# A change to a kernel

A Trainium2 kernel in raw Bass. Each change is traced through the code before it is run; then its result is given, and at the end why.

## The inputs

From the reference program:

~~~python
kernel_name = 'mk_flamingo_gated_d2_seqx_r8_1e4a97'
~~~

The reference program's inputs, by name, type and shape:

~~~text
x: float32 [16, 256, 128]
ctx_1024: float32 [16, 64, 128]
mask_BxS2_if1: int32 [16, 64]
mask_BxS2_ik0: int32 [16, 64]
g_xattn: float32 [2]
g_ffn: float32 [2]
L0_xattn_Wq: float32 [128, 128]
L0_xattn_Wk: float32 [128, 128]
L0_xattn_Wv: float32 [128, 128]
L0_xattn_Wo: float32 [128, 128]
L0_ffn_wqkv: float32 [2, 128, 1536]
L0_ffn_q_scale: float32 [2, 64]
L0_ffn_k_scale: float32 [2, 64]
L0_ffn_wo: float32 [2, 512, 128]
L0_ffn_ln_g: float32 [2, 128]
L0_ffn_ln_b: float32 [2, 128]
L0_ffn_w1: float32 [2, 128, 682]
L0_ffn_b1: float32 [2, 682]
L0_ffn_w2: float32 [2, 341, 128]
L0_ffn_b2: float32 [2, 128]
L1_xattn_Wq: float32 [128, 128]
L1_xattn_bq: float32 [128]
L1_xattn_Wk: float32 [128, 128]
L1_xattn_bk: float32 [128]
L1_xattn_Wv: float32 [128, 128]
L1_xattn_bv: float32 [128]
L1_xattn_Wfc: float32 [128, 128]
L1_xattn_bfc: float32 [128]
L1_ffn_router_w: float32 [8, 128]
L1_ffn_w1: float32 [128, 1536]
L1_ffn_w2: float32 [1536, 128]
~~~

## The kernel

This version passes the check below. Parts that the changes do not touch are left out, as marked.

~~~python
from contextlib import ExitStack
import numpy as np
import concourse.bass as bass
from concourse import mybir
F32 = mybir.dt.float32
F32R = mybir.dt.float32r
BF16 = mybir.dt.bfloat16
I32 = mybir.dt.int32
U32 = mybir.dt.uint32
ALU = mybir.AluOpType
ACT = mybir.ActivationFunctionType
AX_X = mybir.AxisListType.X
P = 128
D = 128
B, S, SC = 16, 256, 64
T = B * S // P
UPS = S // P
XH, XD = 16, 8
XP = XH // 2
HALF = D // 2
LH, LD, WIN = 8, 64, 64
LP = LH // 2
INNER = LH * LD
QK_SCALE = 8
HID = 341
HCH = [128, 128, 85]
EW = [128] * 4 + [256] * 4
E = len(EW)
CH = sum(EW) // P
UNROLL = 4
AWAY = -2.0e38
LOCAL_AWAY = -1.0e24
PADDED = -1.0e38
def position_tables():
# ... lines 35 to 40 left out
    base = (half + f(0.4 * LD)) / f(1.4 * LD)
    power = (t - f(S // 2)) / f(WIN // 2)
    sc = np.power(base[None, :], power[:, None])
    sc = np.concatenate([sc, sc], -1).astype(f)
    cos, sin = np.cos(fr).astype(f), np.sin(fr).astype(f)
    sgn = np.concatenate([-np.ones(LD // 2, f), np.ones(LD // 2, f)])
    c = np.stack([cos * sc * f(QK_SCALE), cos / sc], 1)
    s = np.stack([sin * sc * sgn * f(QK_SCALE), sin / sc * sgn], 1)
    lay = lambda a: a.reshape(UPS, P, 2, LD).transpose(1, 0, 2, 3).reshape(P, -1).astype(f)
    return lay(c), lay(s)
def constants():
    f = np.float32
    p = np.arange(P)
    cos, sin = position_tables()
    own = (p[:, None] % HALF // XD == np.arange(XH // 2)[None, :]).astype(f)
    tri = np.zeros((P, P), f)
    tri[HALF, :] = 1
    tri[HALF + 1:, 0:WIN - 1] = np.eye(WIN - 1)
    k = np.arange(SC)
    causal = np.zeros((P, SC), f)
    causal[HALF + 1:] = np.where(k[None, :] > k[:SC - 1, None], AWAY, 0)
    half = (p[:, None] // SC == np.arange(2)[None, :]).astype(f)
    iota = np.broadcast_to(np.arange(E, dtype=f), (P, E))
    own_pad = own.copy()
    own_pad[HALF] = 1
    c32 = np.concatenate([np.eye(P, dtype=f), own, own_pad, half, iota, cos, sin, tri, causal], 1)
    x, q = p // WIN, p % WIN
    m = np.zeros((P, UPS, 2, WIN), f)
    k = np.arange(WIN)
    for u in range(UPS):
        for w in (2 * u, 2 * u + 1):
            for slot, kw in enumerate(local_keys(w)):
                rel = None if kw is None else k[None, :] + (kw - w) * WIN - q[:, None]
                bad = np.ones((P, WIN), bool) if rel is None else (rel > 0) | (rel < -WIN)
                m[:, u, slot] = np.where((x == w % 2)[:, None], np.where(bad, LOCAL_AWAY, 0), m[:, u, slot])
    c16 = np.concatenate([np.eye(P, dtype=f), m.reshape(P, -1)], 1)
    return np.ascontiguousarray(c32), np.ascontiguousarray(c16.astype(f))
def local_keys(w):
    return (w, w - 1 if w else None) if w % 2 == 0 else (w - 1, w)
def after(eng, sem, count):
    if count > 0:
        eng.wait_ge(sem, count)
def settle(eng, totals):
    for sem, count in totals:
        eng.wait_ge(sem, count)
class Shared:
    def __init__(self, nc, a, out, ctx):
        self.nc, self.a, self.out, self.ctx = nc, a, out, ctx
        def sb(name, cols, dt=F32, rows=P):
            return ctx.enter_context(nc.sbuf_tensor(name, [rows, cols], dt))
        self.x, self.y = sb("x", T * D), sb("y", T * D)
        self.c32 = sb("c32", a["c32"].shape[1])
        self.c16 = sb("c16", a["c16"].shape[1], BF16)
        c32, c16 = self.c32, self.c16
# ... lines 95 to 100 left out
        self.iota = c32[:, o:o + E]
        o += E
        self.cos_t, self.sin_t = c32[:, o:o + nt], c32[:, o + nt:o + 2 * nt]
        o += 2 * nt
        self.tri, self.causal = c32[:, o:o + P], c32[:, o + P:o + P + SC]
        self.ident16 = c16[:, 0:P]
        self.lmask = c16[:, P:].rearrange("p (u n) -> p u n", u=UPS)
        self.small = sb("small", 64)
        small = self.small
        self.neg_half, self.one = small[:, 0:1], small[:, 1:2]
        self.tg, self.graw = small[:, 2:6], small[:, 6:10]
        self.bq, self.bk, self.bvc = small[:, 10:12], small[:, 12:14], small[:, 14:15]
        self.wq = [sb(f"wq{l}", 2 * D) for l in range(2)]
# ... lines 114 to 126 left out
        self.s_aw, self.s_mw, self.s_ew = (ctx.enter_context(nc.semaphore(i)) for i in ("aw", "mw", "ew"))
        self.n_aw, self.n_mw = 16 * 8, 16 * 13
    def sem(self, name):
        return self.ctx.enter_context(self.nc.semaphore(name))
def tok(t, n):
    return t[:, D * n:D * n + D]
def col(v):
    return v.rearrange("(p o) -> p o", o=1)
def load_twice(eng, dst, src, signal):
    for e in range(2):
        eng.dma_start(dst.rearrange("p (i e c) -> p i e c", i=2, e=2)[:, :, e, :], src.rearrange("p (i c) -> p i c", i=2))\
            .then_inc(signal, 16)
def load_bias_twice(eng, dst, src, signal):
    for e in range(2):
        for i in range(2):
            eng.dma_start(dst[HALF * e:HALF * e + HALF, i:i + 1], col(src[HALF * i:HALF * i + HALF])).then_inc(signal, 16)
class Phase:
    def __init__(self, g, name):
        self.g, self.name = g, name
        self.mem, self.taken = ExitStack(), [{}, {}]
    def sb(self, label, cols, dt=F32, rows=P):
        return self.mem.enter_context(self.g.nc.sbuf_tensor(f"{self.name}_{label}", [rows, cols], dt))
    def many(self, label, n, cols, dt=F32):
        return [self.sb(f"{label}{i}", cols, dt) for i in range(n)]
    def bank(self, label, at, n=1):
        with ExitStack() as mem:
            if at:
                mem.enter_context(self.g.nc.psum_tensor(f"{self.name}_{label}_below", [P, 512 * at], F32))
            return mem.enter_context(self.g.nc.psum_tensor(f"{self.name}_{label}", [P, 512 * n], F32))
    def take(self, pe, l, label):
        for sem, count in self.taken[l][label]:
            pe.wait_ge(sem, count)
    def close(self):
        self.mem.close()
def load_attention_weights(eng, g, l, part):
    a, (i, j) = g.a, divmod(part - 2, 3)
    if part == 0:
        src, dst = a["L0_ffn_wqkv"][l], g.wqkv[:, :]
    elif part == 1:
        src, dst = a["L0_ffn_wo"][l].rearrange("(c p) d -> p c d", p=P), g.lwo[:, :].rearrange("p (c d) -> p c d", d=D)
    else:
        v, lo = a[("L0_ffn_q_scale", "L0_ffn_k_scale")[i]][l], (LD * i, 2 * LD + LD * i, 2 * LD + LD * i + LD // 2)[j]
        of = (slice(0, LD), slice(LD // 2, LD), slice(0, LD // 2))[j]
        src, dst = v[of].partition_broadcast(P), g.scl[:, lo:lo + of.stop - of.start]
    eng.dma_start(dst, src).then_inc(g.s_aw, 16)
def load_mlp_weights(sp, g, l):
    a, bias = g.a, g.a["L0_ffn_b1"][l]
    sp.dma_start(g.mw1[:, :], a["L0_ffn_w1"][l]).then_inc(g.s_mw, 16)
    sp.dma_start(g.vec[:, 0:1], col(a["L0_ffn_ln_g"][l])).then_inc(g.s_mw, 16)
    sp.dma_start(g.vec[:, 1:2], col(a["L0_ffn_ln_b"][l])).then_inc(g.s_mw, 16)
    for c, k in enumerate(HCH):
        sp.dma_start(g.mw2[0:k, D * c:D * c + D], a["L0_ffn_w2"][l][P * c:P * c + k, :]).then_inc(g.s_mw, 16)
        sp.dma_start(g.vec[0:k, 2 + c:3 + c], col(bias[P * c:P * c + k])).then_inc(g.s_mw, 16)
        sp.dma_start(g.vec[0:k, 5 + c:6 + c], col(bias[HID + P * c:HID + P * c + k])).then_inc(g.s_mw, 16)
    sp.dma_start(g.mw2[HCH[2]:HCH[2] + 1, 2 * D:3 * D], a["L0_ffn_b2"][l].rearrange("(o d) -> o d", o=1)).then_inc(g.s_mw, 16)
def load_expert_weights(sp, g):
    a = g.a
    sp.dma_start(g.w1[:, :], a["L1_ffn_w1"]).then_inc(g.s_ew, 16)
    sp.dma_start(g.rw[:, :], a["router_wT"]).then_inc(g.s_ew, 16)
    sp.dma_start(g.w2[:, :].rearrange("p (c d) -> p c d", d=D), a["L1_ffn_w2"].rearrange("(c p) d -> p c d", p=P))\
        .then_inc(g.s_ew, 16)
class Norm:
    def __init__(self, g, name):
        self.g = g
        self.s_st, self.s_rs, self.s_nm = (g.sem(f"{name}_{i}") for i in ("stats", "rstd", "norm"))
    def stats(self, v, k, t, src):
        after(v, self.s_nm, k - 1)
        v.bn_stats(t[:, 0:6], src).then_inc(self.s_st, 1)
        v.wait_ge(self.s_st, 2 * k + 1)
        v.bn_aggr(t[:, 6:8], t[:, 0:6]).then_inc(self.s_st, 1)
    def rstd(self, g, k, t):
        g.wait_ge(self.s_st, 2 * k + 2)
        after(g, self.s_nm, k - 1)
        g.tensor_scalar(t[:, 8:9], t[:, 7:8], 1e-5, None, ALU.add).then_inc(self.s_rs, 1)
        g.wait_ge(self.s_rs, 2 * k + 1)
        g.tensor_tensor(t[:, 9:10], t[:, 8:9], self.g.neg_half, ALU.pow).then_inc(self.s_rs, 1)
    def norm(self, v, k, t, dst, src):
        v.wait_ge(self.s_rs, 2 * k + 2)
        v.tensor_scalar(dst, src, t[:, 6:7], t[:, 9:10], ALU.subtract, ALU.mult).then_inc(self.s_nm, 1)
class Setup(Phase):
# ... lines 207 to 221 left out
        self.ps_a, self.ps_b, self.ps_c = self.bank("ps_a", 0, 2), self.bank("ps_b", 2, 2), self.bank("ps_c", 6, 2)
# ... lines 223 to 225 left out
    def totals(self):
        return [(self.s_key, 48), (self.s_val, 16), (self.s_id, 16), (self.s_tri, 16), (self.s_row0, 16), (self.s_row1, 16),
                (self.s_mc, 32), (self.s_g, 32), (self.s_val1, 16), (self.s_key1, 32), (self.s_bk, 80), (self.s_bq, 64), (self.s_rest, 32),
                (self.s_clear, 2), (self.s_tanh, 1), (self.s_c16, 1), (self.s_k, 4), (self.s_ks, 4), (self.s_kl, 4), (self.s_md, 4),
                (self.s_mk, 2), (self.s_km0, 2), (self.s_mr, 1), (self.s_vp, 4), (self.s_ve, 4), (self.s_vq, 4), (self.s_v1, 4)]
    def load_x(self, sp, i):
        lo, hi = self.x_parts[i:i + 2]
        sp.dma_start(self.g.x[:, D * lo:D * hi].rearrange("p (t d) -> p t d", d=D),
                     self.g.a["x"].rearrange("b (u p) d -> p (b u) d", p=P)[:, lo:hi, :]).then_inc(self.s_x[i], 16)
# ... lines 235 to 263 left out
    def product_k(self, pe, l, i):
        for j in range(2):
            at = slice(512 * j, 512 * j + 512)
            m = pe.matmul(self.ps_k[l][i][:, at], self.g.wk[l][:, P * i:P * i + P], self.ctxT[:, at], start=True, stop=True)
        m.then_inc(self.s_k, 1)
    def product_v(self, pe, l, q, ps):
        for i in range(4):
            b = 4 * q + i
            for lo, at, n in ((0, SC * b - SC, P),) if b else ((0, SC * (B - 1), SC), (SC, 0, SC)):
                m = pe.matmul(ps[lo:lo + n, D * i:D * i + D], self.ctxT[:, at:at + n], self.wv[l][:, :], start=True, stop=True)
        return m
# ... lines 275 to 297 left out
    def loads(self, act):
        g, a = self.g, self.g.a
        load_twice(act, g.wk[0][:, :], a["L0_xattn_WkT"], self.s_key)
        act.dma_start(self.wv[0][:, :], a["L0_xattn_WvT"]).then_inc(self.s_val, 16)
        load_twice(act, g.wq[0][:, :], a["L0_xattn_WqT"], self.s_wq[0])
    def copy_k(self, act, l, i):
        act.wait_ge(self.s_k, 2 * l + i + 1)
        act.activation(self.g.kT[l][:, B * SC * i:B * SC * i + B * SC], self.ps_k[l][i][:, :], ACT.Identity,
                       bias=self.g.bk[:, i:i + 1] if l else 0.0).then_inc(self.s_ks, 1)
        if not l:
            act.activation(self.g.kTm[0:HALF, B * SC * i:B * SC * i + B * SC], self.ps_k[l][i][0:HALF, :], ACT.Copy)\
                .then_inc(self.s_km0, 1)
    def scalar(self, act, l, s):
# ... lines 311 to 314 left out
        if s in (3, 4):
            for q in (2 * s - 6, 2 * s - 5):
                act.wait_ge(self.s_vq, q + 1)
                act.activation(g.vall[1][:, 512 * q:512 * q + 512], self.ps_v1[q], ACT.Copy).then_inc(self.s_v1, 1)
        if s == 2:
            act.wait_ge(self.s_bk, 80)
            for i in range(2):
                self.copy_k(act, 1, i)
        if s == 5:
            act.wait_ge(self.s_g, 32)
            act.activation(g.tg, g.graw, ACT.Tanh).then_inc(self.s_tanh, 1)
    def small_parts(self, v, l, i):
        v.wait_ge(self.s_ks, 2 * l + i + 1)
        low, src = self.g.kT[l][HALF:P, B * SC * i:B * SC * i + B * SC], self.ps_k[l][i][HALF:P, :]
        if l:
            v.scalar_tensor_tensor(out=low, in0=src, scalar=self.g.bk[HALF:P, i:i + 1], in1=low, op0=ALU.add, op1=ALU.subtract)\
                .then_inc(self.s_kl, 1)
        else:
            v.tensor_tensor(low, src, low, ALU.subtract).then_inc(self.s_kl, 1)
    def masked_v(self, v, q):
        g = self.g
        v.wait_ge(self.s_vp, q + 1)
        v.tensor_tensor(g.vall[0][:, 512 * q:512 * q + 512].rearrange("p (b d) -> p b d", d=D),
                        self.ps_v0[q].rearrange("p (b d) -> p b d", d=D),
                        self.maskw[:, 4 * q:4 * q + 4].unsqueeze(2).broadcast_to([P, 4, D]), ALU.mult).then_inc(self.s_ve, 1)
    def vector(self, v, l, s):
        g = self.g
        if s == -3:
            v.wait_ge(self.s_row0, 16)
            self.pad_row(v, 0)
            v.wait_ge(self.s_mc, 32)
            v.tensor_scalar(g.maskc[:, :], self.maskci[:, :], 0.0, None, ALU.not_equal).then_inc(self.s_md, 1)
            for rows, to, at in ((slice(SC, P), slice(0, B), slice(0, B)), (slice(0, SC), slice(1, B), slice(0, B - 1)),
                                 (slice(0, SC), slice(0, 1), slice(B - 1, B))):
                v.tensor_scalar(self.maskw[rows, to], self.maskci[rows, at], 0.0, None, ALU.not_equal).then_inc(self.s_md, 1)
        if s == 0:
            for i in range(2):
# ... lines 352 to 364 left out
    def pad_row(self, v, l):
        row = slice(HALF, HALF + 1)
        for i in range(2):
            v.tensor_scalar(self.g.kTm[row, B * SC * i:B * SC * i + B * SC], self.g.mask1[row, :] if l else self.maski[0][row, :], 0.0,
                            -1e10 * XD ** 0.5 if l else PADDED, ALU.is_equal, ALU.mult).then_inc(self.s_mk, 1)
# ... lines 370 to 375 left out
        c, wait = divmod(s - 2 * T - 8, 3)
# ... lines 377 to 390 left out
LAG = 8
class Cross(Phase):
# ... lines 393 to 405 left out
        self.on, self.onT = self.many("on", 2, D), self.many("onT", 2, D)
        self.st, self.stat = self.many("st", 4, 32), self.many("stat", 2, 2 * XH)
# ... lines 408 to 411 left out
    def rooted(self, l, n):
        return 3 * ((T + LAG) * l + n + 1)
    def sync(self, sp, l, s):
        if s == 0 and not l:
            for part in range(8):
                load_attention_weights(sp, self.g, 0, part)
            load_mlp_weights(sp, self.g, 0)
    def tensor(self, pe, l, s):
        g = self.g
        ps_s, ps_t, ps_x, ps_q, ps_o, ps_w = self.banks[l]
# ... lines 422 to 571 left out
        ps_s, _, _, ps_q, ps_o, ps_w = self.banks[l]
# ... lines 573 to 666 left out
    def gpsimd(self, p, l, s):
# ... lines 668 to 709 left out
        if 0 <= n < T:
# ... lines 711 to 729 left out
            p.wait_ge(self.s_kb, k + 1)
def load_shifted(sp, h, s_d, src, n, k):
    r = n % UNROLL
    sp.dma_start(h[r][:, 0:64], src[:, D * n:D * n + 64]).then_inc(s_d[r], 16)
    sp.dma_start(h[r][1:P, 64:D], src[0:P - 1, D * n + 64:D * n + D]).then_inc(s_d[r], 16)
    if n % 2:
        sp.dma_start(h[r][0:1, 64:D], src[P - 1:P, D * n - 64:D * n]).then_inc(s_d[r], 16)
def landed(k):
    return (48 if k % 2 else 32) * (k // UNROLL + 1)
class Local(Phase):
    def __init__(self, g):
        super().__init__(g, "a")
        self.mem = g.ctx
        self.s_tab, self.s_z, self.s_h, self.s_hc, self.s_vc, self.s_t, self.s_kc, self.s_s, self.s_en, self.s_et, self.s_o, \
            self.s_oc, self.s_y, self.s_yc, self.s_qk, self.s_v, self.s_sq, self.s_r, self.s_ss, self.s_n, self.s_hr, \
            self.s_wh, self.s_wr, self.s_nq, self.s_qc, self.s_mx, self.s_e, self.s_ec = (g.sem(f"a_{i}") for i in (
                "tab", "z", "h", "hc", "vc", "t", "kc", "s", "en", "et", "o", "oc", "y", "yc", "qk", "v", "sq", "r", "ss", "n",
                "hr", "wh", "wr", "nq", "qc", "mx", "e", "ec"))
        self.s_d, self.s_vx = [g.sem(f"a_d{i}") for i in range(UNROLL)], [g.sem(f"a_vx{i}") for i in range(2)]
        nt = UPS * 2 * LD
        self.rtab = self.sb("rtab", 2 * nt)
        self.h = self.many("h", UNROLL, D)
        self.hT, self.hTr = self.many("hT", UNROLL, D, F32R), self.many("hTr", UNROLL, D, F32R)
        self.wqh, self.wqr = self.sb("wqh", 3 * INNER, F32R), self.sb("wqr", 3 * INNER, F32R)
        self.sq = self.sb("sq", 2 * INNER)
        self.rot, self.rot2 = self.many("rot", 2, 2 * INNER), self.sb("rot2", 2 * INNER)
        self.stat = self.many("stat", UNROLL, 64)
# ... lines 757 to 760 left out
    def late(self):
        self.mem = ExitStack()
        self.qT = self.many("qT", 2, LP * P)
        self.kTr = self.many("kTr", 2, LP * S)
        self.vt, self.vx = self.many("vt", UNROLL, INNER), self.many("vx", 2, INNER)
        self.e, self.eT = self.many("e", 2, LP * 2 * P), self.many("eT", 2, LP * 2 * P)
        self.oT = self.many("oT", 2, INNER)
    def sync(self, sp, l, s):
# ... lines 769 to 771 left out
        if 0 <= n < T:
            k = T * l + n
            if l:
                sp.wait_ge(self.mlp.s_yc, n + 1)
            else:
                sp.wait_ge(self.cross.s_yn, n + 1)
            after(sp, self.s_h, k - UNROLL + 1)
            load_shifted(sp, self.h, self.s_d, self.g.y, n, k)
        if s == 16 and l:
            sp.wait_ge(self.mlp.s_y, T)
            sp.wait_ge(self.mlp.s_ac, 3 * T)
            load_mlp_weights(sp, self.g, 1)
        if s == 20 and l:
            load_expert_weights(sp, self.g)
    def project_h(self, pe, dst, n, lo):
        h, hr = self.hT[n % UNROLL], self.hTr[n % UNROLL]
        pe.matmul(dst, h[:, :], self.wqh[:, lo:lo + 512], start=True, stop=False)
        pe.matmul(dst, h[:, :], self.wqr[:, lo:lo + 512], start=False, stop=False)
        return pe.matmul(dst, hr[:, :], self.wqh[:, lo:lo + 512], start=False, stop=True)
    def scores(self, pe, ps_s, pair, e, x, u, b):
        rows, at = slice(LD * e, LD * e + LD), P * (LP * e + pair)
        ky = self.kTr[b % 2][rows, S * pair:S * pair + S].rearrange("p (w k) -> p w k", k=WIN)
        own, other = local_keys(2 * u + x)
        if other is None:
            ky = ky[:, own:own + 1, :].broadcast_to([LD, 2, WIN])
        elif other < own:
            ky = ky[:, other:own + 1, :][:, ::-1, :]
        else:
            ky = ky[:, own:other + 1, :]
        dst = ps_s[WIN * x:WIN * x + WIN, at:at + P].rearrange("p (w k) -> p w k", k=WIN)
        return pe.matmul(dst, self.qT[u][rows, P * pair + WIN * x:P * pair + WIN * x + WIN], ky, start=False, stop=(pair == LP - 1))
    def tensor(self, pe, l, s):
        g = self.g
        ps_qk, ps_t, ps_a, ps_b, ps_s = self.banks[l]
        end = T * l + T
        if s == 0:
            if not l:
                settle(pe, self.setup.totals())
            pe.wait_ge(self.s_wh, l + 1)
            pe.wait_ge(self.s_wr, l + 1)
        n = s - 4
        if 0 <= n < T:
# ... lines 814 to 816 left out
            if n == 0:
                self.take(pe, l, "b")
            self.project_h(pe, ps_b[:, :], n, 1024).then_inc(self.s_v, 1)
        n = s - 7
        if 0 <= n < T:
            k = T * l + n
            pe.wait_ge(self.s_oc, k + 1)
            after(pe, self.s_yc, k)
            pe.wait_ge(self.s_hc, min(k + 7, end))
            pe.wait_ge(self.s_hr, min(k + 7, end))
            for pair in range(LP):
                m = pe.matmul(ps_a[:, 0:D], self.oT[n % 2][:, P * pair:P * pair + P], g.lwo[:, D * pair:D * pair + D],
# ... lines 829 to 831 left out
        if 0 <= n < T:
            k, u, b = T * l + n, n % 2, n // 2
            pe.wait_ge(self.s_qc, k + 1)
            pe.wait_ge(self.s_kc, k + 1)
            after(pe, self.s_e, 8 * k)
            if n == 0:
                self.take(pe, l, "s")
            for e in range(2):
                pe.matmul(ps_s[:, 512 * e:512 * e + 512], g.ident16, g.lmask[:, u, :].unsqueeze(1).broadcast_to([P, LP, P]),
                          start=True, stop=False)
            for pair in range(LP):
                for e in range(2):
                    for x in range(2):
                        m = self.scores(pe, ps_s, pair, e, x, u, b)
            m.then_inc(self.s_s, 1)
        n = s - 1
        if 0 <= n < T:
# ... lines 849 to 853 left out
            if n == 0:
                self.take(pe, l, "qk")
            self.project_h(pe, ps_qk[:, 0:INNER], n, 0).then_inc(self.s_qk, 1)
        n = s - 3
        if 0 <= n < T:
            k = T * l + n
            pe.wait_ge(self.s_n, 4 * k + 4)
            pe.wait_ge(self.s_nq, k + 1)
            after(pe, self.s_ec, k - 2)
            after(pe, self.s_qc, k)
            after(pe, self.s_kc, k)
            if n == 0:
                self.take(pe, l, "t")
# ... lines 867 to 870 left out
        if 0 <= n < T:
            k = T * l + n
            pe.wait_ge(self.s_d[n % UNROLL], landed(k))
            after(pe, self.s_hc, k)
            after(pe, self.s_hr, k)
# ... lines 876 to 878 left out
            pe.transpose(ps_a[:, 0:P], self.h[n % UNROLL][:, :], g.ident).then_inc(self.s_h, 1)
        n = s - 6
        if 0 <= n < T:
            k, u, b = T * l + n, n % 2, n // 2
            pe.wait_ge(self.s_ec, k + 1)
            if u:
                pe.wait_ge(self.s_vx[0], k // 2 + 1)
                pe.wait_ge(self.s_vx[1], k // 2 + 1)
            pe.wait_ge(self.s_vc, min(k + 3, end))
            for pair in range(LP):
                for x in range(2):
                    vv = self.vx[b % 2] if 2 * u + x == 2 else self.vt[n % UNROLL]
                    for e in range(2):
                        at = P * (LP * e + pair) + WIN * x
                        m = pe.matmul(ps_b[LD * e:LD * e + LD, P * pair + WIN * x:P * pair + WIN * x + WIN],
                                      vv[:, P * pair + LD * e:P * pair + LD * e + LD],
                                      self.eT[u][:, at:at + WIN], start=True, stop=True)
            m.then_inc(self.s_o, 1)
        n = s - 5
        if 0 <= n < T:
            k = T * l + n
            pe.wait_ge(self.s_en, k + 1)
            pe.wait_ge(self.s_qc, min(k + 3, end))
            pe.wait_ge(self.s_kc, min(k + 3, end))
            for i in range(2 * LP):
                m = pe.transpose(ps_t[:, P * i:P * i + P], self.e[n % 2][:, P * i:P * i + P], g.ident)
            m.then_inc(self.s_et, 1)
        n = s - 1
        if 0 <= n < T:
            k = T * l + n
            after(pe, self.s_sq, 2 * k)
            after(pe, self.s_r, 4 * k)
            self.project_h(pe, ps_qk[:, INNER:], n, INNER).then_inc(self.s_qk, 1)
    def scalar(self, act, l, s):
        g = self.g
        ps_qk, ps_t, ps_a, ps_b, ps_s = self.banks[l]
        if s == -3:
            if not l:
                settle(act, self.setup.totals())
            act.wait_ge(g.s_aw, g.n_aw * (l + 1))
            act.activation(self.wqh[:, :], g.wqkv[:, :], ACT.Copy).then_inc(self.s_wh, 1)
        n = s - 4
        if 0 <= n < T:
            k, u, b = T * l + n, n % 2, n // 2
            rows = slice(0, WIN) if u else slice(WIN, P)
            act.wait_ge(self.s_v, k + 1)
            after(act, self.s_o, k - 2)
            act.activation(self.vx[b % 2][rows, :], ps_b[rows, :], ACT.Copy).then_inc(self.s_vx[u], 1)
            act.activation(self.vt[n % UNROLL][:, :], ps_b[:, :], ACT.Copy).then_inc(self.s_vc, 1)
        n = s - 1
        if 0 <= n < T:
            k = T * l + n
            act.wait_ge(self.s_qk, 2 * k + 1)
            after(act, self.s_ss, k)
            act.activation(self.sq[:, 0:INNER], ps_qk[:, 0:INNER], ACT.Square).then_inc(self.s_sq, 1)
        n = s - 3
        if 0 <= n < T:
            k, u, b = T * l + n, n % 2, n // 2
            act.wait_ge(self.s_t, k + 1)
            after(act, self.s_s, k - 2)
            act.activation(self.kTr[b % 2][:, :].rearrange("p (r t) -> p r t", t=S)[:, :, P * u:P * u + P],
                           ps_t[:, 512:1024].rearrange("p (r t) -> p r t", t=P), ACT.Copy).then_inc(self.s_kc, 1)
        n = s
        if 0 <= n < T:
            k = T * l + n
            act.wait_ge(self.s_h, k + 1)
            after(act, self.s_v, k - UNROLL + 1)
            act.activation(self.hT[n % UNROLL][:, :], ps_a[:, 0:P], ACT.Copy).then_inc(self.s_hc, 1)
        n = s - 4
        if 0 <= n < T:
            k, stat = T * l + n, self.stat[n % UNROLL]
            act.wait_ge(self.s_mx, 3 * k + 2)
            after(act, self.s_et, k - 1)
            for i in range(2 * LP):
                e, pair = divmod(i, LP)
                root = 48 + 2 * pair + e
                act.activation(self.e[n % 2][:, P * i:P * i + P], ps_s[:, P * i:P * i + P], ACT.Exp, bias=stat[:, 24 + i:25 + i],
                               scale=stat[:, root:root + 1], accum_out=stat[:, 8 + i:9 + i]).then_inc(self.s_e, 1)
        n = s - 1
        if 0 <= n < T:
            k = T * l + n
            act.wait_ge(self.s_qk, 2 * k + 2)
            after(act, self.s_ss, k)
            act.activation(self.sq[:, INNER:], ps_qk[:, INNER:], ACT.Square).then_inc(self.s_sq, 1)
        n = s - 5
        if 0 <= n < T:
            k = T * l + n
            act.wait_ge(self.s_et, k + 1)
            after(act, self.s_o, k - 1)
            act.activation(self.eT[n % 2][:, :], ps_t[:, :], ACT.Copy).then_inc(self.s_ec, 1)
    def rotate(self, v, ps_qk, n, k, i):
        nt, at, u = UPS * 2 * LD, slice(INNER * i, INNER * i + INNER), n % 2
        qk, out1, out2 = (t[:, at].rearrange("p (h d) -> p h d", d=LD) for t in (ps_qk, self.rot[u], self.rot2))
        lo = 2 * LD * u + LD * i
        cos_, sin_ = self.rtab[:, lo:lo + LD], self.rtab[:, nt + lo:nt + lo + LD]
        v.tensor_tensor(out1, qk, cos_.unsqueeze(1).broadcast_to([P, LH, LD]), ALU.mult).then_inc(self.s_r, 1)
        swapped = qk.rearrange("p h (o d) -> p h o d", o=2)[:, :, ::-1, :]
        v.tensor_tensor(out2.rearrange("p h (o d) -> p h o d", o=2), swapped,
                        sin_.rearrange("p (o d) -> p o d", o=2).unsqueeze(1).broadcast_to([P, LH, 2, LD // 2]), ALU.mult)\
            .then_inc(self.s_r, 1)
    def vector(self, v, l, s):
        g = self.g
        ps_qk, ps_t, ps_a, ps_b, ps_s = self.banks[l]
# ... lines 982 to 992 left out
        if s == -2:
            v.wait_ge(self.s_wh, l + 1)
            v.tensor_tensor(self.wqr[:, :], g.wqkv[:, :], self.wqh[:, :], ALU.subtract).then_inc(self.s_wr, 1)
        n = s - 5
        if 0 <= n < T:
            k, stat = T * l + n, self.stat[n % UNROLL]
            v.wait_ge(self.s_e, 8 * k + 8)
            v.reciprocal(stat[:, 16:24], stat[:, 8:16]).then_inc(self.s_mx, 1)
        n = s - 7
        if 0 <= n < T:
            v.wait_ge(self.s_y, T * l + n + 1)
            v.tensor_tensor(tok(g.y, n), ps_a[:, 0:D], tok(g.y, n), ALU.add).then_inc(self.s_yc, 1)
        n = s - 2
        if 0 <= n < T:
            k = T * l + n
            v.wait_ge(self.s_sq, 2 * k + 2)
            after(v, self.s_n, 4 * (k - 4) + 2)
            v.reduce_sum(self.stat[n % UNROLL][:, 32:48], self.sq[:, :].rearrange("p (h d) -> p h d", d=LD), axis=AX_X)\
                .then_inc(self.s_ss, 1)
        n = s - 4
        if 0 <= n < T:
            k, stat = T * l + n, self.stat[n % UNROLL]
            v.wait_ge(self.s_s, k + 1)
            after(v, self.s_en, k - 3)
            v.tensor_reduce(stat[:, 0:8], ps_s[:, :].rearrange("p (r k) -> p r k", k=P), AX_X, ALU.max, negate=True)\
                .then_inc(self.s_mx, 1)
            v.wait_ge(self.s_mx, 3 * k + 1)
            v.wait_ge(self.s_n, 4 * k + 2)
            v.tensor_tensor(stat[:, 24:32].rearrange("p (e r) -> p e r", e=2), stat[:, 0:8].rearrange("p (e r) -> p e r", e=2),
                            stat[:, 48:56].rearrange("p (r e) -> p e r", e=2), ALU.mult).then_inc(self.s_mx, 1)
        n = s - 3
        if 0 <= n < T:
            k = T * l + n
            v.wait_ge(self.s_t, k + 1)
            after(v, self.s_s, k - 1)
            v.tensor_copy(self.qT[n % 2][:, :], ps_t[:, 0:512]).then_inc(self.s_qc, 1)
        n = s - 2
        if 0 <= n < T:
            k = T * l + n
            v.wait_ge(self.s_sq, 2 * k + 2)
            after(v, self.s_t, k - 1)
            after(v, self.s_n, 4 * (k - 1) + 3)
            self.rotate(v, ps_qk, n, k, 1)
        n = s - 6
        if 0 <= n < T:
            k = T * l + n
            v.wait_ge(self.s_o, k + 1)
            after(v, self.s_y, k - 1)
            v.tensor_copy(self.oT[n % 2][:, :], ps_b[:, :]).then_inc(self.s_oc, 1)
        n = s
        if 0 <= n < T:
# ... lines 1044 to 1048 left out
        if 0 <= n < T:
            k = T * l + n
            v.wait_ge(self.s_sq, 2 * k + 1)
            after(v, self.s_t, k - 1)
            after(v, self.s_nq, k)
            self.rotate(v, ps_qk, n, k, 0)
        n = s - 1
        if 0 <= n < T:
            k, r = T * l + n, self.rot[n % 2][:, 0:INNER]
            v.wait_ge(self.s_r, 4 * k + 2)
            v.tensor_tensor(r, r, self.rot2[:, 0:INNER], ALU.add).then_inc(self.s_nq, 1)
    def clear(self, p):
        for t in self.h[::UPS]:
            p.memset(t[0:1, 64:D], 0.0).then_inc(self.s_z, 1)
        p.wait_ge(self.s_z, 2)
    def gpsimd(self, p, l, s):
        g = self.g
        if s == -3 and not l:
            settle(p, self.setup.totals())
            self.clear(p)
            self.mlp.clear(p)
        n = s - 5
        if 0 <= n < T:
            k = T * l + n
            p.wait_ge(self.s_mx, 3 * k + 3)
            e3 = self.e[n % 2][:, :].rearrange("p (r k) -> p r k", k=P)
            p.tensor_tensor(e3, e3, self.stat[n % UNROLL][:, 16:24].unsqueeze(2).broadcast_to([P, 8, P]), ALU.mult)\
                .then_inc(self.s_en, 1)
        n = s - 2
        if 0 <= n < T:
            k, t = T * l + n, self.stat[n % UNROLL]
            r = self.rot[n % 2][:, INNER:]
            p.wait_ge(self.s_ss, k + 1)
            p.tensor_scalar(t[:, 32:48], t[:, 32:48], 1e-24, None, ALU.max).then_inc(self.s_n, 1)
            p.wait_ge(self.s_n, 4 * k + 1)
            after(p, self.s_e, 8 * (k - 3))
            p.tensor_tensor(t[:, 48:64], t[:, 32:48], g.neg_half.broadcast_to([P, 16]), ALU.pow).then_inc(self.s_n, 1)
            p.wait_ge(self.s_r, 4 * k + 4)
            p.tensor_tensor(r, r, self.rot2[:, INNER:], ALU.add).then_inc(self.s_n, 1)
        n = s - 2
        if 0 <= n < T:
            k, t = T * l + n, self.stat[n % UNROLL]
            p.wait_ge(self.s_n, 4 * k + 3)
            r = self.rot[n % 2][:, INNER:].rearrange("p (h d) -> p h d", d=LD)
            p.tensor_tensor(r, r, t[:, 56:64].unsqueeze(2).broadcast_to([P, LH, LD]), ALU.mult).then_inc(self.s_n, 1)
class Mlp(Phase):
    def __init__(self, g):
        super().__init__(g, "f")
        self.mem = g.ctx
        self.s_z, self.s_t, self.s_hc, self.s_g, self.s_a, self.s_y, self.s_yc, self.s_gl, self.s_ac, self.s_up = (
            g.sem(f"f_{i}") for i in ("z", "t", "hc", "g", "a", "y", "yc", "gl", "ac", "up"))
        self.s_d = [g.sem(f"f_d{i}") for i in range(UNROLL)]
# ... lines 1101 to 1108 left out
    def sync(self, sp, l, s):
        if s == 0 and not l:
            sp.wait_ge(self.s_z, 2)
        n = s
        if 0 <= n < T:
            k = T * l + n
            sp.wait_ge(self.local.s_yc, k + 1)
            after(sp, self.ln.s_nm, k - UNROLL + 1)
            load_shifted(sp, self.h, self.s_d, self.g.y, n, k)
# ... lines 1118 to 1228 left out
    def clear(self, p):
        for t in self.h[::UPS]:
            p.memset(t[0:1, 64:D], 0.0).then_inc(self.s_z, 1)
        p.wait_ge(self.s_z, 2)
        for t in self.act:
            p.memset(t[64:P, 2 * P:3 * P], 1.0).then_inc(self.s_z, 1)
        p.wait_ge(self.s_z, 4)
    def gpsimd(self, p, l, s):
        n = s - 2
        if 0 <= n < T:
            self.ln.rstd(p, T * l + n, self.st[n % 2])
        if l and 13 <= s < 17:
            self.experts.low(p, s - 13)
class Experts(Phase):
# ... lines 1243 to 1253 left out
        self.probs, self.ri = self.sb("rt", 8 * 64), self.many("ri", 2, E, U32)
        own = self.sb("up", CH * 512)
        self.up = [[(g.y if c < 8 else g.vall[0])[:, 512 * (c % 8):512 * (c % 8) + 512] for c in range(CH)],
                   [own[:, 512 * c:512 * c + 512] for c in range(CH)]]
# ... lines 1258 to 1261 left out
    def results(self, n):
        return self.ps_z if n > T - 4 and n % 2 else self.ps_y
    def rt(self, n):
        return self.probs[:, 64 * (n % 8):64 * (n % 8) + 64]
    def sync(self, sp, l, s):
        g = self.g
        n = s - 8
        if 0 <= n < T:
            sp.wait_ge(self.s_up, n + 1)
            sp.dma_start(g.out.rearrange("b s d -> (b s) d")[P * n:P * n + P, :], tok(g.x, n)).then_inc(self.s_out, 16)
        if n == T - 1:
            sp.wait_ge(self.s_out, 16 * T)
    def rounded(self, act, i):
        at = slice(CH * P // 4 * i, CH * P // 4 * i + CH * P // 4)
        if i == 0:
            act.wait_ge(self.g.s_ew, 48)
        act.activation(self.w1h[:, at], self.g.w1[:, at], ACT.Copy).then_inc(self.s_wh, 1)
    def low(self, p, i):
        at = slice(CH * P // 4 * i, CH * P // 4 * i + CH * P // 4)
        p.wait_ge(self.s_wh, i + 1)
        p.tensor_tensor(self.w1l[:, at], self.g.w1[:, at], self.w1h[:, at], ALU.subtract).then_inc(self.s_wl, 1)
# ... lines 1283 to 1365 left out
        rt, t, ti = self.rt(n), self.rt(i), self.ri[i % 2]
# ... lines 1367 to 1411 left out
    def gpsimd(self, p, l, s):
# ... lines 1413 to 1417 left out
        if 0 <= n < T:
# ... lines 1419 to 1425 left out
            p.wait_ge(self.s_comb, 4 * n + 3)
            p.tensor_tensor(t[:, 40:48], t[:, 24:32], t[:, 32:40], ALU.add).then_inc(self.s_comb, 1)
def build(nc, a, out):
    with ExitStack() as ctx:
# ... lines 1430 to 1434 left out
        local, mlp = Local(g), Mlp(g)
# ... lines 1436 to 1440 left out
        cross.mlp, local.cross, local.mlp, mlp.local, mlp.experts, experts.cross = mlp, cross, mlp, local, experts, cross
        cross.taken[0] = {"x": [], "q": [], "s": [(setup.s_ve, 4)], "t": [(setup.s_v1, 2)],
                          "o": [(setup.s_v1, 3)], "w": [(setup.s_v1, 4)]}
        local.taken[0] = {"a": [(cross.s_hc, T)], "qk": [(cross.s_sm, 2 * T)], "t": [(cross.s_tc, T)],
                          "b": [(cross.s_qc, T), (cross.s_qr, T)],
                          "s": [(cross.s_oc, T), (cross.s_on, 2 * T), (cross.s_nc, T), (cross.s_up, T)]}
        for l in range(2):
            k = T * (l + 1)
            mlp.taken[l] = {"x": [(local.s_sq, 2 * k), (local.s_r, 4 * k)], "g": [(local.s_e, 8 * k)],
                            "a": [(local.s_ec, k), (local.s_qc, k), (local.s_kc, k)],
                            "y": [(local.s_yc, k), (local.s_oc, k), (local.s_vc, k)] + [(s, k // 2) for s in local.s_vx]}
        local.taken[1] = {"qk": [(mlp.s_gl, 3 * T)], "a": [(mlp.s_hc, T)], "b": [(mlp.s_hc, T)], "t": [(mlp.s_ac, 3 * T)],
                          "s": [(mlp.s_yc, T)]}
        cross.taken[1] = {"x": [(mlp.s_hc, 2 * T)], "q": [(mlp.s_hc, 2 * T)], "s": [(mlp.s_gl, 6 * T)], "t": [(mlp.s_ac, 6 * T)],
                          "o": [(mlp.s_yc, 2 * T)], "w": [(mlp.s_yc, 2 * T)]}
        experts.taken[0] = {"x": [(cross.s_hc, 2 * T)], "r": [(cross.s_qc, 2 * T), (cross.s_qr, 2 * T)],
                            "h": [(cross.s_sm, 4 * T), (cross.s_oc, 2 * T), (cross.s_on, 4 * T)], "y": [(cross.s_tc, 2 * T)]}
# ... lines 1458 to 1463 left out
        def turn(step):
            live = [x for x in stages if x[2] - 15 <= step]
            for j in (0, 3, 5):
                if stages[j + 2][2] - 3 <= step < stages[j + 2][2] + 8:
                    return live
            return reversed(stages)
        block = ctx.enter_context(nc.Block())
        @block.sync
        def _(sp):
            for step in steps:
                for stage, l, start in turn(step):
                    stage.sync(sp, l, step - start)
        @block.tensor
        def _(pe):
            for step in steps:
                for stage, l, start in turn(step):
                    stage.tensor(pe, l, step - start)
        @block.scalar
        def _(act):
            setup.loads(act)
            for step in steps:
                for stage, l, start in turn(step):
                    stage.scalar(act, l, step - start)
        @block.vector
        def _(v):
            for step in steps:
                for stage, l, start in turn(step):
                    stage.vector(v, l, step - start)
        @block.gpsimd
        def _(p):
            for step in steps:
                for stage, l, start in turn(step):
                    stage.gpsimd(p, l, step - start)
_AS_IS = ["x", "mask_BxS2_if1", "mask_BxS2_ik0", "g_xattn", "g_ffn", "L0_ffn_wqkv", "L0_ffn_q_scale", "L0_ffn_k_scale",
          "L0_ffn_wo", "L0_ffn_ln_g", "L0_ffn_ln_b", "L0_ffn_w1", "L0_ffn_b1", "L0_ffn_w2", "L0_ffn_b2", "L1_xattn_bq",
          "L1_xattn_bk", "L1_xattn_bv", "L1_xattn_bfc", "L1_ffn_w1", "L1_ffn_w2"]
_TRANSPOSED = {"L0_xattn_WqT": "L0_xattn_Wq", "L0_xattn_WkT": "L0_xattn_Wk", "L0_xattn_WvT": "L0_xattn_Wv",
               "L0_xattn_WoT": "L0_xattn_Wo", "L1_xattn_WqT": "L1_xattn_Wq", "L1_xattn_WkT": "L1_xattn_Wk",
               "L1_xattn_WvT": "L1_xattn_Wv", "L1_xattn_WfcT": "L1_xattn_Wfc", "router_wT": "L1_ffn_router_w"}
def kernel(**inputs):
# ... lines 1504 to 1512 left out
    for name, v in arrays.items():
        key = f"in_{name}_dram"
        sent[key] = v
        args[name] = nc.dram_tensor(key, v.shape, mybir.dt.from_np(v.dtype), kind="ExternalInput").ap()
    out = nc.dram_tensor("out_0_dram", (B, S, D), F32, kind="ExternalOutput").ap()
# ... lines 1518 to 1521 left out
~~~

## The check

Each version is built for the chip and then run in the instruction-level simulator with its race detector on. The run must end, and the outputs must be finite and agree with the reference within bounds. A version can fail by a data race, a semaphore race, a deadlock, NaN or inf, wrong values, a read of memory that it has not written, or a refusal by the build. The simulator fills memory that was never written with NaN and refuses most reads of bytes that still belong to an earlier tile.

## Change 1, to the kernel above

~~~diff
--- before.py
+++ after.py
@@ -22,6 +22,8 @@
 LP = LH // 2
 INNER = LH * LD
 QK_SCALE = 8
+ROOT_SHIFT = 16
+NORM_CAP = 2.0 ** 48
 HID = 341
 HCH = [128, 128, 85]
 EW = [128] * 4 + [256] * 4
@@ -44,8 +46,9 @@
     sc = np.concatenate([sc, sc], -1).astype(f)
     cos, sin = np.cos(fr).astype(f), np.sin(fr).astype(f)
     sgn = np.concatenate([-np.ones(LD // 2, f), np.ones(LD // 2, f)])
-    c = np.stack([cos * sc * f(QK_SCALE), cos / sc], 1)
-    s = np.stack([sin * sc * sgn * f(QK_SCALE), sin / sc * sgn], 1)
+    up = f(2.0 ** (ROOT_SHIFT // 2))
+    c = np.stack([cos * sc * f(QK_SCALE), cos / sc], 1) * up
+    s = np.stack([sin * sc * sgn * f(QK_SCALE), sin / sc * sgn], 1) * up
     lay = lambda a: a.reshape(UPS, P, 2, LD).transpose(1, 0, 2, 3).reshape(P, -1).astype(f)
     return lay(c), lay(s)
 def constants():
@@ -64,15 +67,15 @@
     own_pad = own.copy()
     own_pad[HALF] = 1
     c32 = np.concatenate([np.eye(P, dtype=f), own, own_pad, half, iota, cos, sin, tri, causal], 1)
-    x, q = p // WIN, p % WIN
-    m = np.zeros((P, UPS, 2, WIN), f)
+    q = p % WIN
+    m = np.zeros((P, UPS, 2, 2, WIN), f)
     k = np.arange(WIN)
     for u in range(UPS):
         for w in (2 * u, 2 * u + 1):
             for slot, kw in enumerate(local_keys(w)):
                 rel = None if kw is None else k[None, :] + (kw - w) * WIN - q[:, None]
                 bad = np.ones((P, WIN), bool) if rel is None else (rel > 0) | (rel < -WIN)
-                m[:, u, slot] = np.where((x == w % 2)[:, None], np.where(bad, LOCAL_AWAY, 0), m[:, u, slot])
+                m[:, u, w % 2, slot] = np.where(bad, LOCAL_AWAY, 0)
     c16 = np.concatenate([np.eye(P, dtype=f), m.reshape(P, -1)], 1)
     return np.ascontiguousarray(c32), np.ascontiguousarray(c16.astype(f))
 def local_keys(w):
@@ -104,7 +107,7 @@
         o += 2 * nt
         self.tri, self.causal = c32[:, o:o + P], c32[:, o + P:o + P + SC]
         self.ident16 = c16[:, 0:P]
-        self.lmask = c16[:, P:].rearrange("p (u n) -> p u n", u=UPS)
+        self.lmask = c16[:, P:].rearrange("p (u x n) -> p u x n", u=UPS, x=2)
         self.small = sb("small", 64)
         small = self.small
         self.neg_half, self.one = small[:, 0:1], small[:, 1:2]
@@ -323,6 +326,7 @@
         if s == 5:
             act.wait_ge(self.s_g, 32)
             act.activation(g.tg, g.graw, ACT.Tanh).then_inc(self.s_tanh, 1)
+            act.preload_act_table_set("natural_log_exp_and_others")
     def small_parts(self, v, l, i):
         v.wait_ge(self.s_ks, 2 * l + i + 1)
         low, src = self.g.kT[l][HALF:P, B * SC * i:B * SC * i + B * SC], self.ps_k[l][i][HALF:P, :]
@@ -742,10 +746,10 @@
         self.mem = g.ctx
         self.s_tab, self.s_z, self.s_h, self.s_hc, self.s_vc, self.s_t, self.s_kc, self.s_s, self.s_en, self.s_et, self.s_o, \
             self.s_oc, self.s_y, self.s_yc, self.s_qk, self.s_v, self.s_sq, self.s_r, self.s_ss, self.s_n, self.s_hr, \
-            self.s_wh, self.s_wr, self.s_nq, self.s_qc, self.s_mx, self.s_e, self.s_ec = (g.sem(f"a_{i}") for i in (
+            self.s_wh, self.s_wr, self.s_nq, self.s_qc, self.s_mx, self.s_e, self.s_ec, self.s_rt = (g.sem(f"a_{i}") for i in (
                 "tab", "z", "h", "hc", "vc", "t", "kc", "s", "en", "et", "o", "oc", "y", "yc", "qk", "v", "sq", "r", "ss", "n",
-                "hr", "wh", "wr", "nq", "qc", "mx", "e", "ec"))
-        self.s_d, self.s_vx = [g.sem(f"a_d{i}") for i in range(UNROLL)], [g.sem(f"a_vx{i}") for i in range(2)]
+                "hr", "wh", "wr", "nq", "qc", "mx", "e", "ec", "rt"))
+        self.s_d, self.s_vx = [g.sem(f"a_d{i}") for i in range(UNROLL)], [g.sem(f"a_vx{i}") for i in range(4)]
         nt = UPS * 2 * LD
         self.rtab = self.sb("rtab", 2 * nt)
         self.h = self.many("h", UNROLL, D)
@@ -777,6 +781,13 @@
                 sp.wait_ge(self.cross.s_yn, n + 1)
             after(sp, self.s_h, k - UNROLL + 1)
             load_shifted(sp, self.h, self.s_d, self.g.y, n, k)
+        n = s - 4
+        if 0 <= n < T:
+            k, u, b = T * l + n, n % 2, n // 2
+            rows = slice(0, WIN) if u else slice(WIN, P)
+            sp.wait_ge(self.s_vc, k + 1)
+            after(sp, self.s_o, k - 2 - u)
+            sp.dma_start(self.vx[b % 2][rows, :], self.vt[n % UNROLL][rows, :]).then_inc(self.s_vx[2 * (b % 2) + u], 16)
         if s == 16 and l:
             sp.wait_ge(self.mlp.s_y, T)
             sp.wait_ge(self.mlp.s_ac, 3 * T)
@@ -837,8 +848,10 @@
             if n == 0:
                 self.take(pe, l, "s")
             for e in range(2):
-                pe.matmul(ps_s[:, 512 * e:512 * e + 512], g.ident16, g.lmask[:, u, :].unsqueeze(1).broadcast_to([P, LP, P]),
-                          start=True, stop=False)
+                for x in range(2):
+                    quarter = slice(LD * e, LD * e + LD)
+                    pe.matmul(ps_s[WIN * x:WIN * x + WIN, 512 * e:512 * e + 512], g.ident16[quarter, quarter],
+                              g.lmask[quarter, u, x, :].unsqueeze(1).broadcast_to([LD, LP, P]), start=True, stop=False)
             for pair in range(LP):
                 for e in range(2):
                     for x in range(2):
@@ -857,7 +870,7 @@
         n = s - 3
         if 0 <= n < T:
             k = T * l + n
-            pe.wait_ge(self.s_n, 4 * k + 4)
+            pe.wait_ge(self.s_n, 2 * k + 2)
             pe.wait_ge(self.s_nq, k + 1)
             after(pe, self.s_ec, k - 2)
             after(pe, self.s_qc, k)
@@ -882,8 +895,8 @@
             k, u, b = T * l + n, n % 2, n // 2
             pe.wait_ge(self.s_ec, k + 1)
             if u:
-                pe.wait_ge(self.s_vx[0], k // 2 + 1)
-                pe.wait_ge(self.s_vx[1], k // 2 + 1)
+                pe.wait_ge(self.s_vx[2 * (b % 2)], 16 * (k // 4 + 1))
+                pe.wait_ge(self.s_vx[2 * (b % 2) + 1], 16 * (k // 4 + 1))
             pe.wait_ge(self.s_vc, min(k + 3, end))
             for pair in range(LP):
                 for x in range(2):
@@ -919,18 +932,28 @@
             act.activation(self.wqh[:, :], g.wqkv[:, :], ACT.Copy).then_inc(self.s_wh, 1)
         n = s - 4
         if 0 <= n < T:
-            k, u, b = T * l + n, n % 2, n // 2
-            rows = slice(0, WIN) if u else slice(WIN, P)
+            k = T * l + n
             act.wait_ge(self.s_v, k + 1)
             after(act, self.s_o, k - 2)
-            act.activation(self.vx[b % 2][rows, :], ps_b[rows, :], ACT.Copy).then_inc(self.s_vx[u], 1)
             act.activation(self.vt[n % UNROLL][:, :], ps_b[:, :], ACT.Copy).then_inc(self.s_vc, 1)
+        n = s - 2
+        if 0 <= n < T:
+            k, t = T * l + n, self.stat[n % UNROLL]
+            if l and n == 0:
+                act.preload_act_table_set("natural_log_exp_and_others")
+            act.wait_ge(self.s_ss, 2 * k + 2)
+            act.activation(t[:, 32:48], t[:, 32:48], ACT.Ln, scale=2.0 ** ROOT_SHIFT).then_inc(self.s_rt, 1)
         n = s - 1
         if 0 <= n < T:
             k = T * l + n
             act.wait_ge(self.s_qk, 2 * k + 1)
-            after(act, self.s_ss, k)
+            after(act, self.s_ss, 2 * k - 1)
             act.activation(self.sq[:, 0:INNER], ps_qk[:, 0:INNER], ACT.Square).then_inc(self.s_sq, 1)
+        n = s - 2
+        if 0 <= n < T:
+            k, t = T * l + n, self.stat[n % UNROLL]
+            act.wait_ge(self.s_rt, 2 * k + 1)
+            act.activation(t[:, 48:64], t[:, 32:48], ACT.Exp, scale=-0.5).then_inc(self.s_rt, 1)
         n = s - 3
         if 0 <= n < T:
             k, u, b = T * l + n, n % 2, n // 2
@@ -958,7 +981,7 @@
         if 0 <= n < T:
             k = T * l + n
             act.wait_ge(self.s_qk, 2 * k + 2)
-            after(act, self.s_ss, k)
+            after(act, self.s_ss, 2 * k - 1)
             act.activation(self.sq[:, INNER:], ps_qk[:, INNER:], ACT.Square).then_inc(self.s_sq, 1)
         n = s - 5
         if 0 <= n < T:
@@ -1006,9 +1029,11 @@
         if 0 <= n < T:
             k = T * l + n
             v.wait_ge(self.s_sq, 2 * k + 2)
-            after(v, self.s_n, 4 * (k - 4) + 2)
-            v.reduce_sum(self.stat[n % UNROLL][:, 32:48], self.sq[:, :].rearrange("p (h d) -> p h d", d=LD), axis=AX_X)\
-                .then_inc(self.s_ss, 1)
+            after(v, self.s_rt, 2 * (k - 4) + 2)
+            norms = self.stat[n % UNROLL][:, 32:48]
+            v.reduce_sum(norms, self.sq[:, :].rearrange("p (h d) -> p h d", d=LD), axis=AX_X).then_inc(self.s_ss, 1)
+            v.wait_ge(self.s_ss, 2 * k + 1)
+            v.tensor_scalar(norms, norms, 1e-24, NORM_CAP, ALU.max, ALU.min).then_inc(self.s_ss, 1)
         n = s - 4
         if 0 <= n < T:
             k, stat = T * l + n, self.stat[n % UNROLL]
@@ -1017,7 +1042,7 @@
             v.tensor_reduce(stat[:, 0:8], ps_s[:, :].rearrange("p (r k) -> p r k", k=P), AX_X, ALU.max, negate=True)\
                 .then_inc(self.s_mx, 1)
             v.wait_ge(self.s_mx, 3 * k + 1)
-            v.wait_ge(self.s_n, 4 * k + 2)
+            v.wait_ge(self.s_rt, 2 * k + 2)
             v.tensor_tensor(stat[:, 24:32].rearrange("p (e r) -> p e r", e=2), stat[:, 0:8].rearrange("p (e r) -> p e r", e=2),
                             stat[:, 48:56].rearrange("p (r e) -> p e r", e=2), ALU.mult).then_inc(self.s_mx, 1)
         n = s - 3
@@ -1031,7 +1056,7 @@
             k = T * l + n
             v.wait_ge(self.s_sq, 2 * k + 2)
             after(v, self.s_t, k - 1)
-            after(v, self.s_n, 4 * (k - 1) + 3)
+            after(v, self.s_n, 2 * (k - 1) + 1)
             self.rotate(v, ps_qk, n, k, 1)
         n = s - 6
         if 0 <= n < T:
@@ -1052,11 +1077,6 @@
             after(v, self.s_t, k - 1)
             after(v, self.s_nq, k)
             self.rotate(v, ps_qk, n, k, 0)
-        n = s - 1
-        if 0 <= n < T:
-            k, r = T * l + n, self.rot[n % 2][:, 0:INNER]
-            v.wait_ge(self.s_r, 4 * k + 2)
-            v.tensor_tensor(r, r, self.rot2[:, 0:INNER], ALU.add).then_inc(self.s_nq, 1)
     def clear(self, p):
         for t in self.h[::UPS]:
             p.memset(t[0:1, 64:D], 0.0).then_inc(self.s_z, 1)
@@ -1067,6 +1087,11 @@
             settle(p, self.setup.totals())
             self.clear(p)
             self.mlp.clear(p)
+        n = s - 2
+        if 0 <= n < T:
+            k, r = T * l + n, self.rot[n % 2][:, 0:INNER]
+            p.wait_ge(self.s_r, 4 * k + 2)
+            p.tensor_tensor(r, r, self.rot2[:, 0:INNER], ALU.add).then_inc(self.s_nq, 1)
         n = s - 5
         if 0 <= n < T:
             k = T * l + n
@@ -1076,19 +1101,14 @@
                 .then_inc(self.s_en, 1)
         n = s - 2
         if 0 <= n < T:
-            k, t = T * l + n, self.stat[n % UNROLL]
-            r = self.rot[n % 2][:, INNER:]
-            p.wait_ge(self.s_ss, k + 1)
-            p.tensor_scalar(t[:, 32:48], t[:, 32:48], 1e-24, None, ALU.max).then_inc(self.s_n, 1)
-            p.wait_ge(self.s_n, 4 * k + 1)
-            after(p, self.s_e, 8 * (k - 3))
-            p.tensor_tensor(t[:, 48:64], t[:, 32:48], g.neg_half.broadcast_to([P, 16]), ALU.pow).then_inc(self.s_n, 1)
+            k, r = T * l + n, self.rot[n % 2][:, INNER:]
             p.wait_ge(self.s_r, 4 * k + 4)
             p.tensor_tensor(r, r, self.rot2[:, INNER:], ALU.add).then_inc(self.s_n, 1)
         n = s - 2
         if 0 <= n < T:
             k, t = T * l + n, self.stat[n % UNROLL]
-            p.wait_ge(self.s_n, 4 * k + 3)
+            p.wait_ge(self.s_n, 2 * k + 1)
+            p.wait_ge(self.s_rt, 2 * k + 2)
             r = self.rot[n % 2][:, INNER:].rearrange("p (h d) -> p h d", d=LD)
             p.tensor_tensor(r, r, t[:, 56:64].unsqueeze(2).broadcast_to([P, LH, LD]), ALU.mult).then_inc(self.s_n, 1)
 class Mlp(Phase):
@@ -1448,7 +1468,7 @@
             k = T * (l + 1)
             mlp.taken[l] = {"x": [(local.s_sq, 2 * k), (local.s_r, 4 * k)], "g": [(local.s_e, 8 * k)],
                             "a": [(local.s_ec, k), (local.s_qc, k), (local.s_kc, k)],
-                            "y": [(local.s_yc, k), (local.s_oc, k), (local.s_vc, k)] + [(s, k // 2) for s in local.s_vx]}
+                            "y": [(local.s_yc, k), (local.s_oc, k), (local.s_vc, k)]}
         local.taken[1] = {"qk": [(mlp.s_gl, 3 * T)], "a": [(mlp.s_hc, T)], "b": [(mlp.s_hc, T)], "t": [(mlp.s_ac, 3 * T)],
                           "s": [(mlp.s_yc, T)]}
         cross.taken[1] = {"x": [(mlp.s_hc, 2 * T)], "q": [(mlp.s_hc, 2 * T)], "s": [(mlp.s_gl, 6 * T)], "t": [(mlp.s_ac, 6 * T)],
~~~

### Trace

1. Hunks in order.
- `ROOT_SHIFT = 16`, `NORM_CAP = 2**48`; cos/sin tables times 2^8.
- Mask `m` becomes (P, 2, 2, 2, 64), so `c16` goes from 384 to 640 columns; `lmask` view is `p u x n`.
- Table preloads on ScalarE (Setup s==5; Local l=1, n=0).
- New semaphore `s_rt`; `s_vx` grows from 2 to 4.
- Sync copies `vt` to `vx` by DMA; ScalarE's `vx` copy goes; tensor waits multiples of 16.
- Mask matmul split by e and x.
- `s_n` goes from 4 to 2 per tile, `s_ss` from 1 to 2; Ln and Exp on ScalarE replace the GpSimd max and pow.
- Vector gets the clamp; the q add moves to GpSimd.
- `mlp.taken[...]["y"]` loses `s_vx`.

2. Scaling. Does the 2^8 cancel? Ln gives ln(2^16·ss), and Exp with `scale=-0.5` gives 2^-8/sqrt(ss). Rotated k times `t[:, 56:64]` loses its 2^8. q keeps 2^8 in the scores; the softmax uses `scale=stat[:, root]` with root 2^-8/|q|, and the bias is negative max times the same columns 48:56. The sums come from `ps_qk` before rotation, so they are unscaled. Clamps: 1e-24·65536 = 6.6e-20 up to 2^64, all finite for Ln. Masked scores: -1e24 times a root of at least 2^-32 is about -2.3e14, so Exp gives 0. Values agree.

3. Mask matmuls. For e=1, x=0: stationary `g.ident16[64:128, 64:128]` is a 64×64 identity; moving `lmask[64:128, u, 0, :]` is [64,128], broadcast to [64,4,128] = 512 columns; the output is `ps_s[0:64, 512:1024]`, one bank. Row i receives the mask for q = i, as `q = p % WIN` makes both partition halves alike. x picks `w % 2`, matching query rows 64x to 64x+63. Does the second `start=True` clear the first's bits? The Trainium skill's PSUM page limits the clear to bank × written 32-partition quadrants; x=0 touches quadrants 0,1 and x=1 touches 2,3, disjoint. All scores for e also use rows 64e and bank e, so no bank is written by two different row tiles. `start=False` scores then accumulate on written columns.

4. `c16` growth is 256 bf16 columns, 512 bytes a partition. Its staging and cast lie in left-out Setup lines; `sb("c16", a["c16"].shape[1], BF16)` follows the array. No total can be formed.

5. `vx` DMA. Source: `sp.wait_ge(self.s_vc, k + 1)` follows the ScalarE write of `vt`. For k=0: rows 64:128 of `vt[0]` go to `vx[0]`, sem 0; k=1: rows 0:64, sem 1. Tensor at k=1 waits sems 0 and 1 at 16·(0+1). k=3 waits sems 2,3 at 16; k=5 waits sems 0,1 at 32; k=63 waits 2,3 at 256. Counts fit one DMA per four tiles.
Overwriting `vx[0]`: k=4 waits s_o ≥ 2, k=5 waits 5-2-1 = 2; tile 1, the only reader, has finished. At the layer change, k=32 and 33 both wait 30, covering tile 29.
Can two DMAs mix on one semaphore? The k=4 DMA follows s_o ≥ 2, and tile 1's matmuls waited for sem 0 at 16, so the first has fully landed.

6. Is `vt` overwritten under a DMA? ScalarE tile 4 waits s_o ≥ 2, hence tile 1, which waited both DMAs 0 and 1. Tile 5 waits 3, also past tile 1. Tile 8 waits 6, past tile 5, which needed sem 0 at 32. Closed by `after(act, self.s_o, k - 2)`. The last DMA, k=63, is awaited by tile 63, so nothing is left in flight. Removing `s_vx` from `taken` matches: `ps_b` is now read there by the `s_vc` copy and the `s_oc` copy.

7. Norm columns 32:48. Vector reduce gives s_ss 2k+1, clamp waits it and gives 2k+2; Ln waits 2k+2 and gives s_rt 2k+1; Exp waits that and gives 2k+2. Reuse at k+4 waits s_rt 2k+2, after Exp has read. Squares reuse `sq` after s_ss 2k-1, the reduce of tile k-1; k=0 skips. Exact.

8. Columns 48:64. Exp of tile k replaces tile k-4. Readers: Vector's multiply, ScalarE's softmax scale, GpSimd's k multiply. The removed `after(p, self.s_e, 8 * (k - 3))` was the old guard; what replaces it? ScalarE waited s_mx for tile k-4 (Vector), and s_t for tile k-4, which tensor posts only after `s_n` 2(k-4)+2 (GpSimd). Its own softmax reads are covered by its eT copy's s_et, which follows s_en, which follows s_mx 3(k-4)+3, which follows s_e. That copy runs at step k+1 and Exp at step k+2. Ordered.
New readers: Vector waits s_rt 2k+2 before the multiply, GpSimd waits the same; the softmax is on ScalarE after s_mx 3k+2, which follows Vector's s_rt wait. Closed.

9. q add on GpSimd. `s_r` per tile: q rotation gives 4k+1, 4k+2, k rotation 4k+3, 4k+4. The add waits 4k+2. Vector's next q rotation waits `after(v, self.s_nq, k)`, so `rot2`'s q half is free; `rot` is guarded by s_t k-1. The k half waits s_n 2(k-1)+1, the add of tile k-1. Tensor waits s_nq k+1 and s_n 2k+2. All operands are SBUF, legal for GpSimd. Each of s_nq, s_n, s_ss, s_rt has one incrementing engine.

10. Cycles, taken at step s=20. Sync waits s_vc of tile 16, made by ScalarE from tensor's first projection of that step; neither visible chain needs a later sync instruction, and the loads of tile 20 were issued above it. ScalarE Ln of tile 18 waits Vector's clamp, preceded there by the reciprocal of tile 15 (softmax in step 19) and `y` of tile 13 (tensor, early in step 20). Square of tile 19 waits tensor's qk, after scores of tile 16. Vector's multiply after the max of tile 16 needs s_rt from step 18. GpSimd's q add of tile 18 needs Vector's rotation from step 19; Vector's rotation of tile 19 waits that add. GpSimd's k add of tile 18 waits Vector's rotation earlier in step 20. Tensor transposing tile 17 needs GpSimd's step 19. The `et` of tile 15 needs GpSimd's multiply, then qT and kTr copies of tile 17, which precede on their queues. No cycle. Some tensor and vector waits are left out and untouched.

11. Preloads. Could a missing function give garbage? The Trainium skill's ScalarE page says that exp and ln share `natural_log_exp_and_others`, and that the compiler back end loads a set before any activation needing one. The builder call itself is not documented there.

12. Weighing. No fault follows from the printed lines. The riskiest new access is the `vt` to `vx` DMA; `after(sp, self.s_o, k - 2 - u)` with tensor's paired `s_vx` waits closes it. Residual risk lies in left-out Setup staging and the preload call. The forecast is a pass.

Verdict before the run: it passes the check (chance of passing: 88 in 100).

### Result

The version passed the check. It also gave the right result on a Trainium2 chip.

## Why change 1 passed

A near version failed with a semaphore race:

~~~text
SemaphoreRace: PE (I-2833) waits for semaphore $192 a_vx1 >= 16, which can be met by SP (I-140) (incremented it to 16) and also by SP (I-153) (incremented it to 32): on hardware the wait may pass after either.
~~~

From that version to this one:

~~~diff
--- before.py
+++ after.py
@@ -750,5 +750,5 @@
                 "tab", "z", "h", "hc", "vc", "t", "kc", "s", "en", "et", "o", "oc", "y", "yc", "qk", "v", "sq", "r", "ss", "n",
                 "hr", "wh", "wr", "nq", "qc", "mx", "e", "ec", "rt"))
-        self.s_d, self.s_vx = [g.sem(f"a_d{i}") for i in range(UNROLL)], [g.sem(f"a_vx{i}") for i in range(2)]
+        self.s_d, self.s_vx = [g.sem(f"a_d{i}") for i in range(UNROLL)], [g.sem(f"a_vx{i}") for i in range(4)]
         nt = UPS * 2 * LD
         self.rtab = self.sb("rtab", 2 * nt)
@@ -788,5 +788,5 @@
             sp.wait_ge(self.s_vc, k + 1)
             after(sp, self.s_o, k - 2 - u)
-            sp.dma_start(self.vx[b % 2][rows, :], self.vt[n % UNROLL][rows, :]).then_inc(self.s_vx[u], 16)
+            sp.dma_start(self.vx[b % 2][rows, :], self.vt[n % UNROLL][rows, :]).then_inc(self.s_vx[2 * (b % 2) + u], 16)
         if s == 16 and l:
             sp.wait_ge(self.mlp.s_y, T)
@@ -896,6 +896,6 @@
             pe.wait_ge(self.s_ec, k + 1)
             if u:
-                pe.wait_ge(self.s_vx[0], 16 * (k // 2 + 1))
-                pe.wait_ge(self.s_vx[1], 16 * (k // 2 + 1))
+                pe.wait_ge(self.s_vx[2 * (b % 2)], 16 * (k // 4 + 1))
+                pe.wait_ge(self.s_vx[2 * (b % 2) + 1], 16 * (k // 4 + 1))
             pe.wait_ge(self.s_vc, min(k + 3, end))
             for pair in range(LP):
~~~

The weakest place is the new `vt` to `vx` copy, issued by SP and counted for tensor.

In the near version each `u` had one semaphore. Tile 1's DMA raises `a_vx1` to 16 and tile 3's to 32. For tile 3 the guard `after(sp, self.s_o, k - 2 - u)` is 3-2-1 = 0, which `after` skips, so nothing makes tile 3's DMA follow the tensor wait of tile 1 or the completion of tile 1's DMA. The message shows this: PE's wait for `a_vx1 >= 16` can be met by SP (I-140) or SP (I-153), likely the DMAs of tiles 1 and 3. The race rule comes from the message; the Trainium skill's DMA page gives the ground, since two DMAs in flight on one semaphore can mix their partial increments, and asks for one semaphore per in-flight slot.

Here `self.s_vx[2 * (b % 2) + u]` gives tile 1 semaphore 1, tile 3 semaphore 3 and tile 5 semaphore 1 again. Tile 5's DMA waits for `s_o` at 2, so tile 1's matmuls, which come after their wait for 16, have finished. Tensor's `16 * (k // 4 + 1)` then gives 16, 32, up to 256 for tile 63.

The trace in hindsight. The forecast was right. Step 5 decided it: it asked whether two DMAs can mix on one semaphore and closed that with `s_o` ≥ 2 before tile 4's DMA. The near version's message confirms that this was the live risk. Recounted: 5-2-1 = 2, 32-2 = 30 and 33-2-1 = 30, 16·(63//4+1) = 256, `sq` reuse at 2(k-1)+1 = 2k-1, mask growth 512 bytes. Steps 4, 10 and 11 rested partly on left-out lines or a builder call: the `c16` staging, some tensor and vector waits, and `preload_act_table_set`. The pass settles these for the check, and the right result on the chip agrees.

To carry over. When a copy moves from a compute engine to DMAs counted by a semaphore, check that a DMA on the same semaphore that a wait does not count is issued only after that wait has been met, or after the increments it counts have all arrived. A guard that protects the buffer may be zero for the first trips, so count the semaphores by slots in flight.
